# A change to a kernel

A Trainium2 kernel in raw Bass. Each change is traced through the code before it is run; then its result is given, and at the end why.

## The inputs

The reference program's inputs, by name, type and shape:

~~~text
x: float32 [32, 32, 512]
cond_128: float32 [32, 128]
fside_S_0: float32 [32]
L0_cond_weight: float32 [32, 8, 9]
L0_cond_c_weight: float32 [32, 128]
L0_ffn_gate_w: float32 [512, 8]
L0_ffn_up_w: float32 [512, 1024]
L0_ffn_down_w: float32 [1024, 512]
L0_ffn_fc1_w: float32 [512, 256]
L0_ffn_fc2_w: float32 [256, 512]
L0_ffn_expert_w: float32 [256, 256]
L0_ffn_ln_gamma: float32 [512]
L0_ffn_ln_beta: float32 [512]
L1_cond_W0: float32 [128, 128]
L1_cond_b0: float32 [128]
L1_cond_W1: float32 [128, 128]
L1_cond_b1: float32 [128]
L1_cond_W2: float32 [128, 8]
L1_cond_b2: float32 [8]
L1_cond_weight: float32 [8, 32, 32, 1]
L1_cond_bias_k: float32 [8, 32]
L1_ffn_W: float32 [512, 512]
L1_ffn_b: float32 [512]
L1_ffn_Wq: float32 [256, 512]
L1_ffn_Wk: float32 [256, 512]
L1_ffn_A: float32 [8, 16, 512]
L1_ffn_Bm: float32 [8, 512, 16]
~~~

## The kernel

This version passes the check below. Parts that the changes do not touch are left out, as marked.

~~~python
import math
from contextlib import ExitStack
import concourse.bass as bass
from concourse import mybir
F32 = mybir.dt.float32
F32R = mybir.dt.float32r
ALU = mybir.AluOpType
ACT = mybir.ActivationFunctionType
AX_X = mybir.AxisListType.X
P = 128
BANK = 512
def bass_adaln_ffn(
# ... lines 13 to 41 left out
):
    N, C, L = x.shape
    CD = cond_128.shape[1]
    INT = L0_ffn_up_w.shape[1]
    LAT = L0_ffn_fc1_w.shape[1]
    NE = L0_ffn_gate_w.shape[1]
    KT = L0_cond_weight.shape[2]
    CG = L0_cond_weight.shape[1]
    KE, CHID = L1_cond_W2.shape[1], L1_cond_W0.shape[1]
    E, R, _ = L1_ffn_A.shape
    DK = L1_ffn_Wq.shape[0] // E
    EPS = 1e-5
    SPT = P // C
    TILES = N // SPT
    HALVES = 2
    TPH = TILES // HALVES
    NPH = N // HALVES
    TOKH = TPH * P
    PH = L // P
    IC = INT // P
    LC = LAT // P
    G = C // CG
# ... lines 64 to 66 left out
    QKW = QW + HH
    NWIN = 3
    XW = P + 2
    NR = 3
# ... lines 71 to 74 left out
    with ExitStack() as ctx:
        def sb(name, shape, dt=F32, scope=ctx):
            return scope.enter_context(nc.sbuf_tensor(name, shape, dt))
        def sem(name):
            return ctx.enter_context(nc.semaphore(name))
        PS = ctx.enter_context(nc.psum_tensor("PS", [P, 8, BANK], F32))
        D = [PS[:, b, :] for b in range(4)]
        U = [PS[:, 4, :], PS[:, 5, :]]
        M = [PS[:, 6, :], PS[:, 7, :]]
        QK = [(U[0], U[1]), (M[0], M[1])]
        ident = sb("ident", [P, P])
        ones_r = sb("ones_r", [P, P], F32R)
        ones = sb("ones", [P, P])
        X = sb("X", [P, TILES, L])
        XS = sb("XS", [P, NPH, XW])
        wconv = sb("wconv", [P, NWIN, P])
        up_hi = sb("up_hi", [P, IC, PH, P], F32R)
        up_lo = sb("up_lo", [P, IC, PH, P], F32R)
        dn_hi = sb("dn_hi", [P, IC, L], F32R)
        dn_lo = sb("dn_lo", [P, IC, L], F32R)
# ... lines 95 to 97 left out
        ex_lo = sb("ex_lo", [P, LC, L], F32R)
        gate = sb("gate", [P, PH, NE])
        gate_hl = sb("gate_hl", [P, PH, P], F32R)
# ... lines 101 to 107 stand in the diff
        H_lo = sb("H_lo", [P, PH, TOKH], F32R)
        tf = sb("tf", [P, 2, PH, P])
        sbc = sb("sbc", [P, TOKH])
# ... lines 111 to 121 left out
        pr = sb("pr", [P, QW])
        hw = sb("hw", [P, P])
# ... lines 124 to 137 stand in the diff
            exraw = se("exraw", [P, LC, LAT])
            W0 = se("W0", [CD, CHID])
            W1 = se("W1", [CHID, CHID])
            W2 = se("W2", [CHID, KE])
            b0 = se("b0", [CHID, 1])
            b1 = se("b1", [CHID, 1])
            b2 = se("b2", [N, KE])
# ... lines 145 to 159 stand in the diff
        lat_hi = sb("lat_hi", [P, LC, TOKH], F32R)
        lat_lo = sb("lat_lo", [P, LC, TOKH], F32R)
        diag_hi, diag_lo = lat_hi[:, 0], lat_hi[:, 1]
        with ExitStack() as raw:
            up_raw = sb("up_raw", [P, PH, INT], F32, raw)
            dn_raw = sb("dn_raw", [P, IC, L], F32, raw)
            fc_raw = sb("fc_raw", [P, PH, LAT], F32, raw)
            fc2 = sb("fc2", [P, LC, L], F32, raw)
        qkT_hi = sb("qkT_hi", [P, PH, 2, QKW], F32R)
        qkT_lo = sb("qkT_lo", [P, PH, 2, QKW], F32R)
        wT_hi = sb("wT_hi", [P, PH, L], F32R)
        wT_lo = sb("wT_lo", [P, PH, L], F32R)
        bT_hi = sb("bT_hi", [P, L], F32R)
# ... lines 173 to 182 stand in the diff
        ld_fs = sem("ld_fs")
        ld_wc = sem("ld_wc")
        ld_x = [sem(f"ld_x{i}") for i in range(4)]
        ld_ex = sem("ld_ex")
        ld_fc2 = sem("ld_fc2")
        ld_up = [sem(f"ld_up{i}") for i in range(2)]
        ld_fc = sem("ld_fc")
# ... lines 190 to 195 stand in the diff
        ld_qk = sem("ld_qk")
        ld_ab = sem("ld_ab")
        s_ones = sem("s_ones")
        s_ident = sem("s_ident")
        s_zero = sem("s_zero")
# ... lines 201 to 209 stand in the diff
        s_B0p = sem("s_B0p")
        s_B0 = sem("s_B0")
        s_exTp = sem("s_exTp")
        s_exTh = sem("s_exTh")
        s_exT = sem("s_exT")
        s_fc2h = sem("s_fc2h")
# ... lines 216 to 219 left out
        s_c1p = sem("s_c1p")
        s_c1 = sem("s_c1")
        s_c2p = sem("s_c2p")
        s_c2 = sem("s_c2")
        s_lgp = sem("s_lgp")
        s_att = sem("s_att")
# ... lines 226 to 234 stand in the diff
        s_B1p = sem("s_B1p")
        s_B1 = sem("s_B1")
        s_uph = sem("s_uph")
# ... lines 238 to 245 left out
        xs_v = sem("xs_v")
        xs_a = sem("xs_a")
        s_conv = sem("s_conv")
        s_tf = sem("s_tf")
        s_Hh = sem("s_Hh")
        s_H = sem("s_H")
        s_gatez = sem("s_gatez")
        s_gateh = sem("s_gateh")
        s_gate = sem("s_gate")
# ... lines 255 to 271 left out
        s_relu = sem("s_relu")
        s_sq = sem("s_sq")
# ... lines 274 to 321 left out
        def wg_turned(g):
            flat = fc_raw[:].rearrange("p a b -> p (a b)") if g < G0 else qk_raw[:].rearrange("p c a q -> p (c a q)")
# ... lines 324 to 328 left out
        def groups_after(h, c):
            if h == 0:
                return [c - PH] if c >= PH else []
            return {4: [G0], 5: [G0 + 1, G0 + 2], 6: [G0 + 3, G0 + 4], 7: [G0 + 5]}.get(c, [])
        def conv_bank(T):
            return ((U[0], U[1], D[2], D[3]), (U[0], U[1], M[0], M[1]))[T // TPH][T % TPH]
        def mix_bank(T):
            return (M[T] if T < 2 else D[T % TPH]).rearrange("p (c t) -> p c t", c=PH)
        def bcast_mid(ap, n):
            return ap.unsqueeze(1).broadcast_to([ap.shape[0], n, *ap.shape[1:]])
        def down_done(eng, i):
            h, c = divmod(i, IC)
            if c == IC - 1:
                eng.wait_ge(s_ffn, TPH * (h + 1))
# ... lines 343 to 354 stand in the diff
            dst = XS[C * j:C * (j + 1), a * SPT:b * SPT, 1:1 + P]\
                .rearrange("p (t s) m -> p t s m", s=SPT)[:, :, s]
            if eng is nc.vector:
                return nc.vector.tensor_copy(dst, src)
            return nc.scalar.activation(dst, src, ACT.Copy)
        @block.sync
        def _(sp):
            def load_x(i):
                t0, t1 = XPARTS[i]
                sp.dma_start(X[:, t0:t1, :], xt_dram[:, t0:t1, :]).then_inc(ld_x[i], 16)
            load_x(0)
# ... lines 366 to 383 stand in the diff
            for i in range(2):
                cs = slice(i * IC // 2, (i + 1) * IC // 2)
                sp.dma_start(dn_raw[:, cs, :], dnv[:, cs, :]).then_inc(ld_dn[i], 16)
            load_x(3)
            sp.dma_start(gamma[:], L0_ffn_ln_gamma.partition_broadcast(P)).then_inc(ld_gb, 16)
            sp.dma_start(rowb[:], L0_ffn_ln_beta.partition_broadcast(P)).then_inc(ld_gb, 16)
            def load_blocks(dst, w, sem_):
                wv = w.rearrange("(j c) (p a r) -> a p c j r", c=C, p=PH, r=C)
                for a in range(PH):
                    for p in range(PH):
                        sp.dma_start(dst[C * a:C * (a + 1), p].rearrange("c (j r) -> c j r", r=C), wv[a, p])\
                            .then_inc(sem_, 16)
            for i, w in enumerate((L1_ffn_Wq, L1_ffn_Wk)):
                load_blocks(qk_raw[:, :, i], w, ld_qk)
            sp.wait_ge(s_conv, TILES)
            load_blocks(w_raw, L1_ffn_W, ld_w)
            sp.wait_ge(s_H, TILES)
# ... lines 401 to 407 left out
            sp.wait_ge(s_xb, TILES)
            sp.dma_start(rowb[:], L1_ffn_b.partition_broadcast(P)).then_inc(ld_b, 16)
            for T in range(TILES):
                sp.wait_ge(s_fin, T + 1)
                sp.dma_start(out_dram[:, T, :], X[:, T, :]).then_inc(s_out, 16)
            sp.wait_ge(s_out, 16 * TILES)
        @block.gpsimd
        def _(pool):
            nc.gpsimd.memset(ident[:], 0.0).then_inc(s_ident, 1)
            nc.gpsimd.memset(wc_pad[:], 0.0).then_inc(s_zero, 1)
            pool.wait_ge(s_ident, 1)
            nc.gpsimd.affine_select(out=ident[:], in_=ident[:], compare_op=ALU.not_equal, fill=1.0, base=0,
                                    pattern=[[-1, P]], channel_multiplier=1).then_inc(s_ident, 1)
            nc.gpsimd.memset(gmask[:], 1.0).then_inc(s_gmask, 1)
            pool.wait_ge(s_gmask, 1)
            nc.gpsimd.affine_select(out=gmask[:], in_=gmask[:], compare_op=ALU.is_ge, fill=0.0, base=0,
                                    pattern=[[-CG, G]], channel_multiplier=1).then_inc(s_gmask, 1)
            pool.wait_ge(s_gmask, 2)
            nc.gpsimd.affine_select(out=gmask[:], in_=gmask[:], compare_op=ALU.is_ge, fill=0.0, base=CG - 1,
# ... lines 427 to 435 stand in the diff
            pool.wait_ge(s_fc2h, 1)
            nc.gpsimd.tensor_tensor(fc2_lo, fc2[:], fc2_hi.bitcast(F32), ALU.subtract).then_inc(s_fc2, 1)
            pool.wait_ge(s_fch, 1)
            nc.gpsimd.tensor_tensor(fc_lo[:], fc_raw[:], fc_hi[:].bitcast(F32), ALU.subtract).then_inc(s_fc, 1)
            def split_dn(c):
                pool.wait_ge(s_dnh, c + 1)
                nc.gpsimd.tensor_tensor(dn_lo[:, c, :], dn_raw[:, c, :], dn_hi[:, c, :].bitcast(F32),
                                        ALU.subtract).then_inc(s_dn, 1)
# ... lines 444 to 447 left out
            for s in range(SPT):
                if s:
                    pool.wait_ge(s_BD, s)
                nc.gpsimd.tensor_copy(BD[C * s:C * (s + 1), :, C * s:C * (s + 1)],
                                      agg.rearrange("p o (t s) -> p s t o", s=SPT)[:, s]).then_inc(s_BD, 1)
            pool.wait_ge(s_BD, SPT)
            def add_beta(T):
# ... lines 455 to 462 stand in the diff
                pool.wait_ge(s_mv, T + 1)
                if T >= TPH:
                    pool.wait_ge(s_x1, T - TPH + 1)
                nc.gpsimd.tensor_scalar(ve[:, t:t + 1], mv[:, t, 1:2], EPS, 1.0, ALU.add, ALU.mult)\
# ... lines 467 to 469 left out
            def add_bias(h):
                for t in range(TPH):
                    T = h * TPH + t
                    pool.wait_ge(s_yp, T + 1)
                    nc.gpsimd.tensor_tensor(X[:, T, :], X[:, T, :], rowb[:], ALU.add).then_inc(s_x1b, 1)
# ... lines 475 to 490 left out
            for T in range(TPH, TILES):
# ... lines 492 to 496 left out
        def _(act):
            act.dma_start(wc_nat[:], L0_cond_weight).then_inc(ld_wc, 16)
            act.dma_start(cw_nat[:], L0_cond_c_weight).then_inc(ld_c, 16)
            act.wait_ge(s_ones, 1)
# ... lines 501 to 507 stand in the diff
            def split_dn(c):
                act.wait_ge(ld_dn[c // (IC // 2)], 16)
# ... lines 510 to 517 stand in the diff
                    act.wait_ge(s_sq, i)
                nc.scalar.activation(relu[:], U[i % 2], ACT.Relu).then_inc(s_relu, 1)
            def up_split(i):
# ... lines 521 to 523 left out
                nc.scalar.activation(R_hi[i % NR], U[i % 2], ACT.Copy).then_inc(s_Rh, 1)
            def scale_rows(h):
                act.wait_ge(s_sbp, h + 1)
                nc.scalar.activation(sbc[:], M[0], ACT.Copy).then_inc(s_sb, 1)
            def diag_low(h):
                act.wait_ge(s_suml, h + 1)
                for t in range(TPH):
                    last = nc.scalar.activation(diag_lo[:, t * P:(t + 1) * P], ident[:], ACT.Copy,
                                                scale=ssum_lo[:, t:t + 1].bitcast(F32))
                last.then_inc(s_diagl, 1)
            def gate_copy(h):
# ... lines 535 to 537 left out
                nc.scalar.activation(sbc[0:2 * NE, :], M[0][0:2 * NE, :], ACT.Copy).then_inc(s_gTs, 1)
            def lat_split(n):
                act.wait_ge(s_lats, n + 1)
                if n == 0:
                    act.wait_ge(s_BD, SPT)
                nc.scalar.activation(lat_hi[:, n % LC], M[(n + 1) % LC], ACT.Copy).then_inc(s_lath, 1)
            def group_split(g):
                act.wait_ge(s_wgt, g + 1)
# ... lines 546 to 585 stand in the diff
                    nc.scalar.activation(B1[:, i * BANK:(i + 1) * BANK], D[2 + i], ACT.Copy).then_inc(s_B1, 1)
            for h in range(HALVES):
                i0 = h * IC
                if h:
                    for t in range(TPH):
                        split_H(TPH + t)
# ... lines 592 to 639 left out
            def hw_split(T):
# ... lines 641 to 643 left out
                nc.scalar.activation(hwT_hi[:, T % 2], QK[T % 2][0][:, 0:P], ACT.Copy).then_inc(s_hwh, 1)
# ... lines 645 to 658 left out
            _, b, c, d = range(TILES - 4, TILES)
# ... lines 660 to 665 left out
            hw_split(d)
        @block.vector
# ... lines 668 to 693 stand in the diff
                dve.wait_ge(s_gp, h + 1)
                parts = M[1][:, 0:TPH * 2 * NE].rearrange("p (t v e) -> p t e v", t=TPH, v=2)
                nc.vector.reduce_sum(logit[:], parts, AX_X).then_inc(s_logit, 1)
                dve.wait_ge(s_logit, h + 1)
                for t in range(TPH):
                    last = nc.vector.max(top[:, t], logit[:, t])
                last.then_inc(s_top, 1)
                dve.wait_ge(s_top, h + 1)
                nc.vector.tensor_tensor(ssum[:].unsqueeze(2), top[:, :, 0:1], top[:, :, 1:2], ALU.add)\
# ... lines 703 to 706 left out
                nc.vector.tensor_tensor(ssum_lo[:], ssum[:], ssum_hi[:].bitcast(F32), ALU.subtract).then_inc(s_suml, 1)
                for t in range(TPH):
                    last = nc.vector.tensor_scalar(diag_hi[:, t * P:(t + 1) * P], ident[:],
                                                   ssum_hi[:, t:t + 1].bitcast(F32), None, ALU.mult)
                last.then_inc(s_diag, 1)
            def up_square(i):
                dve.wait_ge(s_relu, i + 1)
                nc.vector.tensor_tensor(U[i % 2], U[i % 2], relu[:], ALU.mult).then_inc(s_sq, 1)
            def up_split(i):
                dve.wait_ge(s_Rh, i + 1)
                nc.vector.tensor_tensor(R_lo[i % NR], U[i % 2], R_hi[i % NR].bitcast(F32),
                                        ALU.subtract).then_inc(s_R, 1)
            def lat_scale(n):
# ... lines 720 to 722 left out
                nc.vector.tensor_tensor(b, b, sbc[:], ALU.mult).then_inc(s_lats, 1)
# ... lines 724 to 742 left out
            def norm_stats(T):
                dve.wait_ge(s_ffn, T + 1)
                nc.vector.bn_stats(st6[:, T % 2], D[T % TPH]).then_inc(s_bn, 1)
# ... lines 746 to 752 left out
                nc.vector.scalar_tensor_tensor(D[T % TPH], D[T % TPH], mv[:, T % TPH, 0:1], gamma[:],
                                               ALU.subtract, ALU.mult).then_inc(s_cen, 1)
            def norm_apply(T):
# ... lines 756 to 758 left out
                nc.vector.scalar_tensor_tensor(X[:, T, :], D[T % TPH], rstd[:, T % TPH:T % TPH + 1], X[:, T, :],
                                               ALU.mult, ALU.add).then_inc(s_x1, 1)
            nc.vector.memset(ones[:], 1.0).then_inc(s_ones, 1)
# ... lines 762 to 764 left out
            nc.vector.tensor_tensor(
                wc_pad[:, PH - 1:PH - 1 + KT, :].rearrange("p k (g i) -> p k g i", g=G),
# ... lines 767 to 797 stand in the diff
            dve.wait_ge(s_att, 1)
# ... lines 799 to 829 stand in the diff
                    nc.vector.transpose(agg[:, b * (C // 2):(b + 1) * (C // 2), :].rearrange("i o n -> i (o n)"),
                                        D[b][0:C, :]).then_inc(s_agg, 1)
            for h in range(HALVES):
                i0 = h * IC
                if h:
# ... lines 835 to 839 left out
                    add_ctx(TPH)
                    norm_apply(2)
                    split_H(TPH)
                    for T in range(TPH + 1, TILES):
                        add_ctx(T)
                        split_H(T)
                    norm_stats(3)
# ... lines 847 to 853 stand in the diff
                    turn_agg()
                up_square(i0 + 1)
                up_split(i0 + 1)
                if h == 0:
                    split_up(5)
                up_square(i0 + 2)
                up_split(i0 + 2)
                for n in range(LC):
                    if h == 0:
                        split_up(6 + n)
# ... lines 864 to 872 left out
            def y_bias(T):
                dve.wait_ge(s_yp, T + 1)
                b = mix_bank(T)
                nc.vector.tensor_tensor(b, b, bcast_mid(B1[:, T * P:(T + 1) * P], PH), ALU.add).then_inc(s_yb, 1)
            def y_split(T):
                hs = slice(T % TPH * P, (T % TPH + 1) * P)
                dve.wait_ge(s_Yh, T + 1)
                nc.vector.tensor_tensor(H_lo[:, :, hs], mix_bank(T), H_hi[:, :, hs].bitcast(F32),
                                        ALU.subtract).then_inc(s_Y, 1)
# ... lines 882 to 891 left out
            def weigh(T):
# ... lines 893 to 898 left out
                for a in range(2):
                    last = nc.vector.scalar_tensor_tensor(
# ... lines 901 to 955 left out
        def _(pe):
# ... lines 957 to 960 left out
            def conv(T):
                if T == TPH:
                    pe.wait_ge(s_R, IC)
# ... lines 964 to 980 stand in the diff
                last.then_inc(s_gT, 1)
# ... lines 982 to 990 stand in the diff
                last.then_inc(s_gp, 1)
            def up(i, part=None):
                h, c = divmod(i, IC)
                if h == 0:
                    pe.wait_ge(s_up, c + 1)
                if part is None:
# ... lines 997 to 1003 stand in the diff
                    last = mm3(U[i % 2][:, part], up_hi[:, c, p], up_lo[:, c, p], H_hi[:, p, part],
                               H_lo[:, p, part], p == 0, p == PH - 1)
                if part.stop == TOKH:
                    last.then_inc(s_upp, 1)
            def scale_rows(h):
                pe.wait_ge(s_diag, h + 1)
                pe.wait_ge(s_diagl, h + 1)
                nc.tensor.matmul(M[0], ones_r[:], diag_hi, start=True, stop=False)
                nc.tensor.matmul(M[0], ones_r[:], diag_lo, start=False, stop=True).then_inc(s_sbp, 1)
            def latent(n):
# ... lines 1014 to 1020 left out
                for p in range(PH):
                    last = mm3(M[(n + 1) % LC], fc_hi[:, p, c * P:(c + 1) * P], fc_lo[:, p, c * P:(c + 1) * P],
                               H_hi[:, p], H_lo[:, p], p == 0, p == PH - 1)
                last.then_inc(s_latp, 1)
            def down(i):
# ... lines 1026 to 1029 left out
                for t in range(TPH):
# ... lines 1031 to 1037 left out
                    last = mm3(D[t], R_hi[i % NR][:, ts], R_lo[i % NR][:, ts], dn_hi[:, c], dn_lo[:, c],
# ... lines 1039 to 1049 left out
            def mix(T):
# ... lines 1051 to 1059 left out
                for p in range(PH):
                    last = nc.tensor.matmul(mix_bank(T)[:, p, :], X[:, T, p * P:(p + 1) * P], BD[:, T],
                                            start=True, stop=True)
                last.then_inc(s_yp, 1)
            def qk(T):
# ... lines 1065 to 1070 left out
                for a in range(2):
                    for p in range(PH):
                        last = mm3(QK[T % 2][a][:, 0:QKW], H_hi[:, p, ts], H_lo[:, p, ts],
                                   qkT_hi[:, p, a], qkT_lo[:, p, a], p == 0, p == PH - 1)
                last.then_inc(s_qkp, 1)
# ... lines 1076 to 1081 left out
            def turn_hw(T):
                pe.wait_ge(s_hw, T + 1)
                nc.tensor.transpose(QK[T % 2][0][:, 0:P], hw[:], ident[:]).then_inc(s_hwp, 1)
            def combine(T):
                pe.wait_ge(s_hwT, T + 1)
                mm3(D[T % TPH], hwT_hi[:, T % 2], hwT_lo[:, T % 2], bT_hi[:], bT_lo[:], False, True)\
                    .then_inc(s_res, 1)
            def turn_expert():
                pe.wait_ge(ld_ex, 16)
                for mc in range(LC):
                    for lc in range(LC):
# ... lines 1093 to 1098 stand in the diff
                for p in range(PH):
                    k0 = PH - 1 + PH * a - p
                    last = nc.tensor.transpose(M[1][:, a * P + p * C:a * P + (p + 1) * C],
                                               wc_pad[:, k0:k0 + PH, :].rearrange("p k c -> p (k c)"),
                                               ident[0:C, 0:C])
            last.then_inc(s_wcT, 1)
# ... lines 1105 to 1135 stand in the diff
                    last = mm3(D[lc], exT_hi[:, mc, ms], exT_lo[:, mc, ms], fc2_hi[:, mc], fc2_lo[:, mc],
                               mc == 0, mc == LC - 1)
                last.then_inc(s_E2p, 1)
# ... lines 1139 to 1167 stand in the diff
                    up(i, slice(0, TOKH // 2))
                if h == 0:
                    turn_att()
                up(h * IC, slice(TOKH // 2, TOKH))
# ... lines 1172 to 1174 left out
                up(h * IC + 1, slice(TOKH // 2, TOKH))
# ... lines 1176 to 1240 left out
~~~

## The check

Each version is built for the chip and then run in the instruction-level simulator with its race detector on. The run must end, and the outputs must be finite and agree with the reference within bounds. A version can fail by a data race, a semaphore race, a deadlock, NaN or inf, wrong values, a read of memory that it has not written, or a refusal by the build. The simulator fills memory that was never written with NaN and refuses most reads of bytes that still belong to an earlier tile.

## Change 1, to the kernel above

~~~diff
--- before.py
+++ after.py
@@ -101,7 +101,7 @@
         logit = sb("logit", [P, TPH, NE])
         gamma = sb("gamma", [P, L])
         rowb = sb("rowb", [P, L])
-        B0 = sb("B0", [P, N * C])
+        B0 = sb("B0", [P, TOKH])
         B1 = sb("B1", [P, N * C])
         BD = sb("BD", [P, TILES, P])
         H_hi = sb("H_hi", [P, PH, TOKH], F32R)
@@ -124,14 +124,21 @@
         hwT_hi = sb("hwT_hi", [P, 2, P], F32R)
         hwT_lo = sb("hwT_lo", [P, 2, P], F32R)
         sm = sb("sm", [P, 2, 4, E])
+        aggb_hl = sb("aggb_hl", [2 * N, C], F32R)
+        attT3 = sb("attT3", [96, N], F32R)
+        attT2 = sb("attT2", [KE, 2, N])
+        turn2 = sb("turn2", [2 * N, N])
+        bk = sb("bk", [KE, C])
         with ExitStack() as early:
             def se(name, shape):
                 return sb(name, shape, F32, early)
             c_nat = se("c_nat", [N, CD])
             cw_nat = se("cw_nat", [C, CD])
-            cT = se("cT", [CD, N])
+            cT = se("cT", [CD, 2, N])
+            rows = se("rows", [2 * N, C])
+            rows_hl = sb("rows_hl", [2 * N, C], F32R, early)
             cwT = se("cwT", [CD, C])
-            fsb = se("fsb", [P, C])
+            fsb = se("fsb", [2 * N, C])
             wc_nat = se("wc_nat", [C, CG, KT])
             wc_pad = se("wc_pad", [C, NWIN * PH + PH - 1, C])
             gmask = se("gmask", [C, G])
@@ -145,15 +152,13 @@
             h1 = se("h1", [CHID, N])
             h2 = se("h2", [CHID, N])
             att = se("att", [N, 4, KE])
-            attT = se("attT", [KE, N])
-            bk = se("bk", [KE, C])
+            att3 = se("att3", [N, 3, 32])
         relu = sb("relu", [P, TOKH])
         ring = sb("ring", [P, NR - 1, 2, TOKH], F32R)
         with ExitStack() as later:
-            wk = sb("wk", [KE, C, C], F32, later)
-            prod1 = sb("prod1", [KE, N, C], F32, later)
-            prod0 = sb("prod0", [CD, N, C], F32, later)
-            agg = prod0[0:C]
+            wk = sb("wk", [96, C, C], F32, later)
+            wk3 = sb("wk3", [96, C, C], F32R, later)
+            agg = sb("agg", [C, N, C], F32, later)
         ring_last = sb("ring_last", [P, 2, TOKH], F32R)
         R_hi = [ring[:, 0, 0], ring[:, 1, 0], ring_last[:, 0]]
         R_lo = [ring[:, 0, 1], ring[:, 1, 1], ring_last[:, 1]]
@@ -173,10 +178,9 @@
         bT_lo = sb("bT_lo", [P, L], F32R)
         w_raw = XS[:].rearrange("p n w -> p (n w)")[:, 0:PH * L].rearrange("p (c l) -> p c l", c=PH)
         tflat = tf[:].rearrange("p a b c -> p (a b c)")
+        fold = up_hi[0:2 * N, IC - 2:IC].rearrange("k c p q -> k (c p q)").rearrange("k (n o) -> k n o", o=C)
         a_raw = tflat[:, 0:L].rearrange("p (c q) -> p c q", c=PH)
         b_raw = tflat[:, L:2 * L]
-        prod0_hi, prod0_lo = (t[:, 0:2, :].rearrange("p a b -> p (a b)") for t in (H_hi, H_lo))
-        prod1_hi, prod1_lo = (dn_lo[0:KE, i:i + 2, :].rearrange("p a b -> p (a b)") for i in (4, 6))
         fc2_hi, fc2_lo = dn_lo[:, 4:6, :], dn_lo[:, 6:8, :]
         exT_hi, exT_lo = (t.rearrange("p (c m) -> p c m", c=LC) for t in (ex_lo[:, 0, :], ex_lo[:, 1, :]))
         ld_c = sem("ld_c")
@@ -190,6 +194,7 @@
         ld_gate = sem("ld_gate")
         ld_dn = [sem(f"ld_dn{i}") for i in range(2)]
         ld_cond = sem("ld_cond")
+        ld_wk = sem("ld_wk")
         ld_gb = sem("ld_gb")
         ld_b = sem("ld_b")
         ld_w = sem("ld_w")
@@ -201,9 +206,17 @@
         s_gmask = sem("s_gmask")
         s_cTp = sem("s_cTp")
         s_cT = sem("s_cT")
-        s_prod0 = sem("s_prod0")
-        s_prod0h = sem("s_prod0h")
-        s_prod0s = sem("s_prod0s")
+        s_turn2 = sem("s_turn2")
+        s_ctxp = sem("s_ctxp")
+        s_ctx = sem("s_ctx")
+        s_rows = sem("s_rows")
+        s_att3 = sem("s_att3")
+        s_wkz = sem("s_wkz")
+        s_wkh = sem("s_wkh")
+        s_wk = sem("s_wk")
+        s_aggbp = sem("s_aggbp")
+        s_aggb = sem("s_aggb")
+        s_rowsb = sem("s_rowsb")
         s_wcp = sem("s_wcp")
         s_wcT = sem("s_wcT")
         s_wconv = sem("s_wconv")
@@ -226,9 +239,7 @@
         s_aexp = sem("s_aexp")
         s_aTp = sem("s_aTp")
         s_aT = sem("s_aT")
-        s_prod1 = sem("s_prod1")
-        s_prod1h = sem("s_prod1h")
-        s_prod1s = sem("s_prod1s")
+        s_aTl = sem("s_aTl")
         s_AGp = sem("s_AGp")
         s_agg = sem("s_agg")
         s_BD = sem("s_BD")
@@ -343,12 +354,13 @@
             else:
                 eng.wait_ge(s_down, h * (IC - 1) + c + 1)
         XPARTS = [(0, 1), (1, 2), (2, TPH), (TPH, TILES)]
-        def phase_copies(eng, t0, t1):
-            for s in range(SPT):
-                for j in range(PH):
-                    if (PH * s + j < 10) == (eng is nc.vector):
-                        last = phase_copy(eng, s, j, t0, t1)
-            return last
+        XV = [10, 10, 8, 10]
+        def xs_ready(T, s):
+            if T < 2:
+                return {0: [(xs_v, 2 * T + 1)], 2: [(xs_v, 2 * T + 2), (xs_a, T + 1)]}.get(s, [])
+            if T == 2:
+                return [[(xs_v, 5)], [(xs_v, 6)], [(xs_a, 3)], [(xs_a, 4)]][s]
+            return [(xs_v, 7), (xs_a, 5)] if T == TPH and s == 0 else []
         def phase_copy(eng, s, j, t0, t1):
             src = X[C * s:C * (s + 1), t0:t1, :].rearrange("p t (m j) -> p t m j", j=PH)[:, :, :, j]
             a, b = t0 % TPH, (t1 - 1) % TPH + 1
@@ -366,18 +378,21 @@
             sp.dma_start(c_nat[:], cond_128).then_inc(ld_c, 16)
             load_x(1)
             load_x(2)
-            sp.dma_start(fsb[:], fside_S_0.partition_broadcast(P)).then_inc(ld_fs, 16)
+            sp.dma_start(fsb[:], fside_S_0.partition_broadcast(2 * N)).then_inc(ld_fs, 16)
             sp.dma_start(exraw[:], L0_ffn_expert_w.rearrange("(c p) m -> p c m", p=P)).then_inc(ld_ex, 16)
+            sp.dma_start(fc2[:], L0_ffn_fc2_w.rearrange("(c p) l -> p c l", p=P)).then_inc(ld_fc2, 16)
+            sp.dma_start(gate[:], L0_ffn_gate_w.rearrange("(m p) e -> m p e", p=PH)).then_inc(ld_gate, 16)
+            upv = L0_ffn_up_w.rearrange("(m p) i -> m p i", p=PH)
+            sp.dma_start(up_raw[:, :, 0:INT // 2], upv[:, :, 0:INT // 2]).then_inc(ld_up[0], 16)
             for dst, src in ((W0, L1_cond_W0), (W1, L1_cond_W1), (W2, L1_cond_W2), (bk, L1_cond_bias_k)):
                 sp.dma_start(dst[:], src).then_inc(ld_cond, 16)
             for dst, src in ((b0, L1_cond_b0), (b1, L1_cond_b1)):
                 sp.dma_start(dst[:], src.rearrange("(p a) -> p a", a=1)).then_inc(ld_cond, 16)
             sp.dma_start(b2[:], L1_cond_b2.partition_broadcast(N)).then_inc(ld_cond, 16)
-            sp.dma_start(wk[:], L1_cond_weight.rearrange("k o i a -> k o (i a)")).then_inc(ld_cond, 16)
-            sp.dma_start(fc2[:], L0_ffn_fc2_w.rearrange("(c p) l -> p c l", p=P)).then_inc(ld_fc2, 16)
-            sp.dma_start(gate[:], L0_ffn_gate_w.rearrange("(m p) e -> m p e", p=PH)).then_inc(ld_gate, 16)
-            upv = L0_ffn_up_w.rearrange("(m p) i -> m p i", p=PH)
-            sp.dma_start(up_raw[:, :, 0:INT // 2], upv[:, :, 0:INT // 2]).then_inc(ld_up[0], 16)
+            sp.wait_ge(s_wkz, 1)
+            for b in range(3):
+                sp.dma_start(wk[32 * b:32 * b + KE], L1_cond_weight.rearrange("k o i a -> k o (i a)"))\
+                    .then_inc(ld_wk, 16)
             sp.dma_start(fc_raw[:], L0_ffn_fc1_w.rearrange("(m p) i -> m p i", p=PH)).then_inc(ld_fc, 16)
             sp.dma_start(up_raw[:, :, INT // 2:INT], upv[:, :, INT // 2:INT]).then_inc(ld_up[1], 16)
             dnv = L0_ffn_down_w.rearrange("(c p) l -> p c l", p=P)
@@ -427,9 +442,15 @@
                                     pattern=[[CG, G]], channel_multiplier=-1).then_inc(s_gmask, 1)
             nc.gpsimd.memset(XS[:, :, 0:1], 0.0)
             nc.gpsimd.memset(XS[:, :, XW - 1:XW], 0.0).then_inc(s_zero, 1)
-            pool.wait_ge(s_cT, 1)
-            nc.gpsimd.tensor_tensor(prod0[:], bcast_mid(cwT[:], N), cT[:].unsqueeze(2).broadcast_to([CD, N, C]),
-                                    ALU.mult).then_inc(s_prod0, 1)
+            nc.gpsimd.memset(turn2[:], 0.0).then_inc(s_turn2, 1)
+            nc.gpsimd.memset(att3[:], 0.0).then_inc(s_att3, 1)
+            pool.wait_ge(s_turn2, 1)
+            nc.gpsimd.affine_select(out=turn2[:], in_=turn2[:], compare_op=ALU.not_equal, fill=1.0, base=0,
+                                    pattern=[[-1, N]], channel_multiplier=1).then_inc(s_turn2, 1)
+            pool.wait_ge(s_turn2, 2)
+            nc.gpsimd.affine_select(out=turn2[:], in_=turn2[:], compare_op=ALU.not_equal, fill=1.0, base=-N,
+                                    pattern=[[-1, N]], channel_multiplier=1).then_inc(s_turn2, 1)
+            nc.gpsimd.memset(wk[:], 0.0).then_inc(s_wkz, 1)
             nc.gpsimd.memset(nhalf[:], -0.5)
             nc.gpsimd.memset(gate_hl[:].bitcast(mybir.dt.uint32), 0).then_inc(s_gatez, 1)
             nc.gpsimd.memset(BD[:], 0.0).then_inc(s_zero, 1)
@@ -455,8 +476,8 @@
                 if T == 0:
                     pool.wait_ge(ld_gb, 32)
                 if T % TPH == 0:
-                    pool.wait_ge(xs_v, 3 + T // TPH)
-                    pool.wait_ge(xs_a, 3 + T // TPH)
+                    pool.wait_ge(xs_v, 6 + T // TPH)
+                    pool.wait_ge(xs_a, 4 + T // TPH)
                 nc.gpsimd.tensor_tensor(X[:, T, :], X[:, T, :], rowb[:], ALU.add).then_inc(s_xb, 1)
             def norm_scale(T):
                 t = T % TPH
@@ -501,7 +522,16 @@
             nc.scalar.activation(ones_r[:], ones[:], ACT.Copy).then_inc(s_ones, 1)
             def shift_copies(i):
                 act.wait_ge(ld_x[i], 16)
-                phase_copies(nc.scalar, *XPARTS[i]).then_inc(xs_a, 1)
+                for q in range(XV[i], SPT * PH):
+                    s, j = divmod(q, PH)
+                    last = phase_copy(nc.scalar, s, j, *XPARTS[i])
+                    if i == 0 and q == 13:
+                        act.wait_ge(s_wcT, 1)
+                        nc.scalar.activation(wconv[:].rearrange("p a q -> p (a q)"), M[1][:, 0:NWIN * P], ACT.Copy)\
+                            .then_inc(s_wconv, 1)
+                    if i == 2 and q == 11:
+                        last.then_inc(xs_a, 1)
+                last.then_inc(xs_a, 1)
             def split_up(c):
                 act.wait_ge(ld_up[c // (IC // 2)], 16)
                 nc.scalar.activation(up_hi[:, c], up_raw[:, :, c * P:(c + 1) * P], ACT.Copy).then_inc(s_uph, 1)
@@ -510,8 +540,15 @@
                 nc.scalar.activation(dn_hi[:, c, :], dn_raw[:, c, :], ACT.Copy).then_inc(s_dnh, 1)
             def split_H(T):
                 t = T % TPH
-                act.wait_ge(s_tf, T + 1)
-                nc.scalar.activation(H_hi[:, :, t * P:(t + 1) * P], tf[:, T % 2], ACT.Copy).then_inc(s_Hh, 1)
+                hs = slice(t * P, (t + 1) * P)
+                if T < TPH:
+                    act.wait_ge(s_conv, T + 1)
+                    nc.scalar.activation(H_hi[:, :, hs].rearrange("m p (n o) -> m p n o", o=C),
+                                         conv_bank(T).rearrange("m (n p o) -> m p n o", n=SPT, p=PH),
+                                         ACT.Copy).then_inc(s_Hh, 1)
+                    return
+                act.wait_ge(s_tf, T - TPH + 1)
+                nc.scalar.activation(H_hi[:, :, hs], tf[:, T % 2], ACT.Copy).then_inc(s_Hh, 1)
             def up_relu(i):
                 act.wait_ge(s_upp, i + 1)
                 if i:
@@ -546,40 +583,41 @@
                 nc.scalar.activation(wg_dst(g, True), wg_turned(g), ACT.Copy).then_inc(s_wgh, 1)
             for i in range(3):
                 shift_copies(i)
-            act.wait_ge(s_prod0, 1)
-            nc.scalar.activation(prod0_hi, prod0[:].rearrange("d n o -> d (n o)"), ACT.Copy).then_inc(s_prod0h, 1)
+            act.wait_ge(ld_fc2, 16)
+            nc.scalar.activation(fc2_hi, fc2[:], ACT.Copy).then_inc(s_fc2h, 1)
             act.wait_ge(s_exTp, 1)
             nc.scalar.activation(exT_hi.rearrange("p c m -> p (c m)"), M[1], ACT.Copy).then_inc(s_exTh, 1)
-            act.wait_ge(ld_fc2, 16)
-            nc.scalar.activation(fc2_hi, fc2[:], ACT.Copy).then_inc(s_fc2h, 1)
-            act.wait_ge(ld_cond, 16 * 8)
+            split_H(0)
+            split_up(0)
+            act.wait_ge(ld_cond, 16 * 7)
             act.wait_ge(s_c1p, 1)
             nc.scalar.activation(h1[:], M[0][:, 0:N], ACT.Gelu, bias=b0[:, 0:1]).then_inc(s_c1, 1)
-            split_H(0)
-            split_up(0)
+            split_H(1)
+            split_H(2)
+            split_up(1)
             act.wait_ge(s_c2p, 1)
             nc.scalar.activation(h2[:], M[0][:, 0:N], ACT.Gelu, bias=b1[:, 0:1]).then_inc(s_c2, 1)
-            split_H(1)
-            split_up(1)
-            split_H(2)
+            split_H(3)
+            act.wait_ge(ld_wk, 48)
+            nc.scalar.activation(wk3[:], wk[:], ACT.Copy).then_inc(s_wkh, 1)
             act.wait_ge(s_att, 3)
             nc.scalar.activation(att[:, 2, :], att[:, 1, :], ACT.Exp, accum_out=att[:, 3, 0:1]).then_inc(s_aexp, 1)
-            split_H(3)
+            act.wait_ge(ld_gate, 16)
+            act.wait_ge(s_gatez, 1)
+            nc.scalar.activation(gate_hl[:, :, 0:NE], gate[:], ACT.Copy).then_inc(s_gateh, 1)
             for i in range(LC):
                 act.wait_ge(s_E2p, i + 1)
                 nc.scalar.activation(ex_hi[:, i, :], D[i], ACT.Copy).then_inc(s_E2h, 1)
+            act.wait_ge(s_B0p, 1)
+            nc.scalar.activation(B0[:], M[1], ACT.Copy).then_inc(s_B0, 1)
             act.wait_ge(s_aTp, 1)
-            nc.scalar.activation(attT[:], M[0][0:KE, 0:N], ACT.Copy).then_inc(s_aT, 1)
-            act.wait_ge(ld_gate, 16)
-            act.wait_ge(s_gatez, 1)
-            nc.scalar.activation(gate_hl[:, :, 0:NE], gate[:], ACT.Copy).then_inc(s_gateh, 1)
+            nc.scalar.activation(attT3[:], M[0][0:96, 0:N], ACT.Copy).then_inc(s_aT, 1)
+            nc.scalar.activation(attT2[:], bcast_mid(M[0][0:KE, 0:N], 2), ACT.Copy).then_inc(s_aT, 1)
             act.wait_ge(ld_fc, 16)
             nc.scalar.activation(fc_hi[:], fc_raw[:], ACT.Copy).then_inc(s_fch, 1)
             split_up(2)
             split_up(3)
             split_up(4)
-            act.wait_ge(s_prod1, 1)
-            nc.scalar.activation(prod1_hi, prod1[:].rearrange("k n o -> k (n o)"), ACT.Copy).then_inc(s_prod1h, 1)
             def make_B1():
                 for i in range(2):
                     act.wait_ge(s_B1p, i + 1)
@@ -668,26 +706,37 @@
         def _(dve):
             def shift_copies(i):
                 dve.wait_ge(ld_x[i], 16)
-                phase_copies(nc.vector, *XPARTS[i]).then_inc(xs_v, 1)
+                for q in range(XV[i]):
+                    s, j = divmod(q, PH)
+                    last = phase_copy(nc.vector, s, j, *XPARTS[i])
+                    if (i < 2 and q == 7) or (i == 2 and q == 3):
+                        last.then_inc(xs_v, 1)
+                last.then_inc(xs_v, 1)
             def split_up(c):
                 dve.wait_ge(s_uph, c + 1)
                 nc.vector.tensor_tensor(up_lo[:, c], up_raw[:, :, c * P:(c + 1) * P], up_hi[:, c].bitcast(F32),
                                         ALU.subtract).then_inc(s_up, 1)
             def add_ctx(T):
                 dve.wait_ge(s_conv, T + 1)
-                if T == 0:
-                    dve.wait_ge(s_B0, 2)
-                if T >= 2:
+                if T == TPH:
+                    dve.wait_ge(s_B0, 1)
+                if T >= TPH + 2:
                     dve.wait_ge(s_H, T - 1)
                 nc.vector.tensor_tensor(
                     tf[:, T % 2].rearrange("m p (n o) -> m n p o", o=C),
                     conv_bank(T).rearrange("m (n p o) -> m n p o", n=SPT, p=PH),
-                    B0[:, T * P:(T + 1) * P].rearrange("m (n o) -> m n o", o=C).unsqueeze(2)
+                    B0[:, (T - TPH) * P:(T - TPH + 1) * P].rearrange("m (n o) -> m n o", o=C).unsqueeze(2)
                     .broadcast_to([P, SPT, PH, C]), ALU.add).then_inc(s_tf, 1)
             def split_H(T):
                 t = T % TPH
                 dve.wait_ge(s_Hh, T + 1)
                 hs = slice(t * P, (t + 1) * P)
+                if T < TPH:
+                    nc.vector.tensor_tensor(H_lo[:, :, hs].rearrange("m p (n o) -> m p n o", o=C),
+                                            conv_bank(T).rearrange("m (n p o) -> m p n o", n=SPT, p=PH),
+                                            H_hi[:, :, hs].bitcast(F32).rearrange("m p (n o) -> m p n o", o=C),
+                                            ALU.subtract).then_inc(s_H, 1)
+                    return
                 nc.vector.tensor_tensor(H_lo[:, :, hs], tf[:, T % 2], H_hi[:, :, hs].bitcast(F32),
                                         ALU.subtract).then_inc(s_H, 1)
             def gate_sum(h):
@@ -767,31 +816,32 @@
                 wc_nat[:].rearrange("p i k -> p k i").unsqueeze(2).broadcast_to([C, KT, G, CG]),
                 gmask[:].unsqueeze(1).unsqueeze(3).broadcast_to([C, KT, G, CG]), ALU.mult).then_inc(s_wcp, 1)
             shift_copies(0)
-            dve.wait_ge(s_wcT, 1)
-            nc.vector.tensor_copy(wconv[:].rearrange("p a q -> p (a q)"), M[1][:, 0:NWIN * P]).then_inc(s_wconv, 1)
             dve.wait_ge(s_cTp, 1)
-            nc.vector.tensor_copy(cT[:], M[0][:, 0:N])
+            nc.vector.tensor_copy(cT[:], bcast_mid(M[0][:, 0:N], 2))
             nc.vector.tensor_copy(cwT[:], M[0][:, N:N + C]).then_inc(s_cT, 1)
             shift_copies(1)
             shift_copies(2)
-            dve.wait_ge(s_prod0h, 1)
-            nc.vector.tensor_tensor(prod0_lo, prod0[:].rearrange("d n o -> d (n o)"), prod0_hi.bitcast(F32),
-                                    ALU.subtract).then_inc(s_prod0s, 1)
+            def fold_rows(hl):
+                return nc.vector.tensor_tensor(fold, bcast_mid(hl[:].bitcast(F32), N),
+                                               turn2[:].unsqueeze(2).broadcast_to([2 * N, N, C]), ALU.mult)
+            dve.wait_ge(ld_fs, 16)
+            dve.wait_ge(s_ctxp, 1)
+            nc.vector.tensor_tensor(rows[:], M[0][0:2 * N, 64:64 + C], fsb[:], ALU.add).then_inc(s_ctx, 1)
+            dve.wait_ge(s_ctx, 1)
+            nc.vector.tensor_copy(rows_hl[:], rows[:]).then_inc(s_ctx, 1)
+            dve.wait_ge(s_ctx, 2)
+            nc.vector.tensor_tensor(rows_hl[N:2 * N], rows[N:2 * N], rows_hl[N:2 * N].bitcast(F32),
+                                    ALU.subtract).then_inc(s_ctx, 1)
+            dve.wait_ge(s_ctx, 3)
+            dve.wait_ge(s_turn2, 3)
+            fold_rows(rows_hl).then_inc(s_rows, 1)
             dve.wait_ge(s_exTh, 1)
             nc.vector.tensor_tensor(exT_lo.rearrange("p c m -> p (c m)"), M[1],
                                     exT_hi.rearrange("p c m -> p (c m)").bitcast(F32), ALU.subtract).then_inc(s_exT, 1)
-            dve.wait_ge(ld_fs, 16)
-            for i in range(2):
-                dve.wait_ge(s_B0p, i + 1)
-                nc.vector.tensor_tensor(B0[:, i * BANK:(i + 1) * BANK].rearrange("p (n o) -> p n o", o=C),
-                                        D[i].rearrange("p (n o) -> p n o", o=C), bcast_mid(fsb[:], BANK // C),
-                                        ALU.add).then_inc(s_B0, 1)
-            add_ctx(0)
-            add_ctx(1)
             split_H(0)
             split_up(0)
-            add_ctx(2)
             split_H(1)
+            split_H(2)
             split_up(1)
             dve.wait_ge(s_lgp, 1)
             nc.vector.tensor_tensor(att[:, 0, :], M[0][0:N, 0:KE], b2[:], ALU.add).then_inc(s_att, 1)
@@ -799,31 +849,38 @@
             nc.vector.reduce_max(att[:, 3, 1:2], att[:, 0, :], AX_X).then_inc(s_att, 1)
             dve.wait_ge(s_att, 2)
             nc.vector.tensor_scalar(att[:, 1, :], att[:, 0, :], att[:, 3, 1:2], None, ALU.subtract).then_inc(s_att, 1)
-            add_ctx(3)
-            split_H(2)
+            split_H(3)
+            dve.wait_ge(s_wkh, 1)
+            nc.vector.tensor_tensor(wk3[32:64], wk[32:64], wk3[32:64].bitcast(F32), ALU.subtract).then_inc(s_wk, 1)
             dve.wait_ge(s_aexp, 1)
             nc.vector.reciprocal(att[:, 3, 2:3], att[:, 3, 0:1]).then_inc(s_att, 1)
             dve.wait_ge(s_att, 4)
-            nc.vector.tensor_scalar(att[:, 0, :], att[:, 2, :], att[:, 3, 2:3], None, ALU.mult).then_inc(s_att, 1)
-            split_H(3)
+            dve.wait_ge(s_att3, 1)
+            nc.vector.tensor_scalar(att3[:, :, 0:KE], bcast_mid(att[:, 2, :], 3), att[:, 3, 2:3], None, ALU.mult)\
+                .then_inc(s_att, 1)
+            dve.wait_ge(s_gateh, 1)
+            nc.vector.tensor_tensor(gate_hl[:, :, NE:2 * NE], gate[:], gate_hl[:, :, 0:NE].bitcast(F32),
+                                    ALU.subtract).then_inc(s_gate, 1)
             dve.wait_ge(s_E2p, LC)
             for i in range(LC):
                 dve.wait_ge(s_E2h, i + 1)
                 nc.vector.tensor_tensor(ex_lo[:, i, :], D[i], ex_hi[:, i, :].bitcast(F32),
                                         ALU.subtract).then_inc(s_E2, 1)
-            dve.wait_ge(s_gateh, 1)
-            nc.vector.tensor_tensor(gate_hl[:, :, NE:2 * NE], gate[:], gate_hl[:, :, 0:NE].bitcast(F32),
-                                    ALU.subtract).then_inc(s_gate, 1)
             dve.wait_ge(s_aT, 1)
-            nc.vector.tensor_tensor(prod1[:], bcast_mid(bk[:], N), attT[:].unsqueeze(2).broadcast_to([KE, N, C]),
-                                    ALU.mult).then_inc(s_prod1, 1)
+            nc.vector.tensor_tensor(attT3[64:96], M[0][64:96, 0:N], attT3[64:96].bitcast(F32),
+                                    ALU.subtract).then_inc(s_aTl, 1)
             split_up(2)
             split_up(3)
             split_up(4)
-            def split_prod1():
-                dve.wait_ge(s_prod1h, 1)
-                nc.vector.tensor_tensor(prod1_lo, prod1[:].rearrange("k n o -> k (n o)"), prod1_hi.bitcast(F32),
-                                        ALU.subtract).then_inc(s_prod1s, 1)
+            def fold_aggb():
+                dve.wait_ge(s_aggbp, 1)
+                nc.vector.tensor_copy(aggb_hl[:], D[2][0:2 * N, 0:C]).then_inc(s_aggb, 1)
+                dve.wait_ge(s_aggb, 1)
+                nc.vector.tensor_tensor(aggb_hl[N:2 * N], D[2][N:2 * N, 0:C], aggb_hl[N:2 * N].bitcast(F32),
+                                        ALU.subtract).then_inc(s_aggb, 1)
+                dve.wait_ge(s_aggb, 2)
+                dve.wait_ge(s_B0p, 1)
+                fold_rows(aggb_hl).then_inc(s_rowsb, 1)
             def turn_agg():
                 dve.wait_ge(s_AGp, 1)
                 for b in range(2):
@@ -847,7 +904,7 @@
                     norm_apply(3)
                 up_square(i0)
                 if h == 0:
-                    split_prod1()
+                    fold_aggb()
                 up_split(i0)
                 gate_sum(h)
                 if h == 0:
@@ -964,17 +1021,29 @@
                 if T == TPH + 2:
                     pe.wait_ge(s_lat, LC)
                 for s in range(SPT):
+                    for sem_, n in xs_ready(T, s):
+                        pe.wait_ge(sem_, n)
                     for a in range(NWIN):
                         last = nc.tensor.matmul(conv_bank(T)[:, s * P:(s + 1) * P],
                                                 XS[:, T % TPH * SPT + s, a:a + P], wconv[:, a],
-                                                start=(a == 0), stop=(a == NWIN - 1))
-                last.then_inc(s_conv, 1)
+                                                start=(a == 0 and (T >= TPH or s == 0)),
+                                                stop=(T >= TPH and a == NWIN - 1))
+                if T >= TPH:
+                    last.then_inc(s_conv, 1)
+            def conv_bias(T):
+                if T == 0:
+                    pe.wait_ge(s_ones, 2)
+                    pe.wait_ge(s_rows, 1)
+                nc.tensor.matmul(conv_bank(T).rearrange("m (n p o) -> m n p o", n=SPT, p=PH), ones_r[0:2 * N, :],
+                                 fold[:, T * SPT:(T + 1) * SPT, :].unsqueeze(2).broadcast_to([2 * N, SPT, PH, C]),
+                                 start=False, stop=True).then_inc(s_conv, 1)
             def gate_rows(h):
                 if h == 0:
                     pe.wait_ge(s_gate, 1)
-                    pe.wait_ge(s_aT, 1)
+                    pe.wait_ge(s_aT, 2)
+                    pe.wait_ge(s_aTl, 1)
                 else:
-                    pe.wait_ge(s_tf, TPH + 3)
+                    pe.wait_ge(s_tf, 3)
                 for p in range(PH):
                     nc.tensor.matmul(M[0], gate_hl[:, p], H_hi[:, p], start=(p == 0), stop=False)
                     last = nc.tensor.matmul(M[0], gate_hl[:, p], H_lo[:, p], start=False, stop=(p == PH - 1))
@@ -982,9 +1051,9 @@
             def gate_logits(h):
                 pe.wait_ge(s_gTs, h + 1)
                 if h == 0:
-                    pe.wait_ge(s_exT, 1)
+                    pe.wait_ge(s_B0, 1)
                 else:
-                    pe.wait_ge(s_tf, TILES)
+                    pe.wait_ge(s_tf, TPH)
                 for t in range(TPH):
                     last = nc.tensor.transpose(M[1][:, t * 2 * NE:(t + 1) * 2 * NE],
                                                sbc[0:2 * NE, t * P:(t + 1) * P], ident[0:2 * NE, 0:2 * NE])
@@ -997,7 +1066,8 @@
                     part = slice(0, TOKH)
                 if c < 2:
                     pe.wait_ge(s_H, TPH * h + part.stop // P)
-                    pe.wait_ge(s_tf, TPH * h + c + 1)
+                    if h:
+                        pe.wait_ge(s_tf, c + 1)
                 if i >= 2:
                     pe.wait_ge(s_R, i - 1)
                 for p in range(PH):
@@ -1093,6 +1163,11 @@
                         last = nc.tensor.transpose(M[1][:, mc * LAT + lc * P:mc * LAT + (lc + 1) * P],
                                                    exraw[:, lc, mc * P:(mc + 1) * P], ident[:])
                 last.then_inc(s_exTp, 1)
+            def warm(n):
+                for _ in range(n):
+                    nc.tensor.matmul(D[0][:, 0:P], ones[:], ones[:], start=True, stop=True)
+            pe.wait_ge(s_ones, 1)
+            warm(7)
             pe.wait_ge(s_ident, 2)
             pe.wait_ge(s_wcp, 1)
             for a in range(NWIN):
@@ -1105,31 +1180,27 @@
             pe.wait_ge(ld_c, 32)
             nc.tensor.transpose(M[0][:, 0:N], c_nat[:], ident[0:N, 0:N])
             nc.tensor.transpose(M[0][:, N:N + C], cw_nat[:], ident[0:C, 0:C]).then_inc(s_cTp, 1)
+            warm(2)
             pe.wait_ge(s_wconv, 1)
             pe.wait_ge(s_zero, 2)
-            for t in range(2):
-                pe.wait_ge(xs_v, t + 1)
-                pe.wait_ge(xs_a, t + 1)
-                conv(t)
+            conv(0)
+            pe.wait_ge(s_cT, 1)
+            nc.tensor.matmul(M[0][0:2 * N, 64:64 + C], cT[:].rearrange("d a n -> d (a n)"), cwT[:],
+                             start=True, stop=True).then_inc(s_ctxp, 1)
+            conv(1)
             turn_expert()
-            pe.wait_ge(s_ones, 2)
-            pe.wait_ge(s_prod0s, 1)
-            for i in range(2):
-                bs = slice(i * BANK, (i + 1) * BANK)
-                nc.tensor.matmul(D[i], ones_r[:], prod0_hi[:, bs], start=True, stop=False)
-                nc.tensor.matmul(D[i], ones_r[:], prod0_lo[:, bs], start=False, stop=True).then_inc(s_B0p, 1)
-            pe.wait_ge(ld_cond, 16 * 8)
-            pe.wait_ge(s_cT, 1)
-            nc.tensor.matmul(M[0][:, 0:N], W0[:], cT[:], start=True, stop=True).then_inc(s_c1p, 1)
-            pe.wait_ge(xs_v, 3)
-            pe.wait_ge(xs_a, 3)
             conv(2)
+            pe.wait_ge(s_ctx, 1)
+            pe.wait_ge(ld_cond, 16 * 7)
+            nc.tensor.matmul(M[0][:, 0:N], W0[:], cT[:, 0], start=True, stop=True).then_inc(s_c1p, 1)
+            for t in range(3):
+                conv_bias(t)
             conv(3)
+            conv_bias(3)
             pe.wait_ge(s_c1, 1)
             nc.tensor.matmul(M[0][:, 0:N], W1[:], h1[:], start=True, stop=True).then_inc(s_c2p, 1)
             pe.wait_ge(s_exT, 1)
             pe.wait_ge(s_fc2, 1)
-            pe.wait_ge(s_B0, 2)
             for lc in range(LC):
                 for mc in range(LC):
                     ms = slice(lc * P, (lc + 1) * P)
@@ -1139,29 +1210,32 @@
                 if lc == 0:
                     pe.wait_ge(s_c2, 1)
                     nc.tensor.matmul(M[0][0:N, 0:KE], h2[:], W2[:], start=True, stop=True).then_inc(s_lgp, 1)
+            nc.tensor.matmul(M[1], ones_r[0:2 * N, :], fold[:, N // 2:N, :].rearrange("k n o -> k (n o)"),
+                             start=True, stop=True).then_inc(s_B0p, 1)
             def turn_att():
                 pe.wait_ge(s_att, 5)
-                nc.tensor.transpose(M[0][0:KE, 0:N], att[:, 0, :], ident[0:N, 0:N]).then_inc(s_aTp, 1)
+                nc.tensor.transpose(M[0][0:96, 0:N], att3[:].rearrange("n b k -> n (b k)"), ident[0:N, 0:N])\
+                    .then_inc(s_aTp, 1)
             def mixing():
-                pe.wait_ge(s_aT, 1)
+                pe.wait_ge(s_aT, 2)
+                pe.wait_ge(s_aTl, 1)
+                pe.wait_ge(s_wk, 1)
                 pe.wait_ge(s_E2, LC)
-                wf = wk[:].rearrange("k o i -> k (o i)")
+                wf = wk3[:].rearrange("k o i -> k (o i)")
+                nc.tensor.matmul(D[2][0:2 * N, 0:C], attT2[:].rearrange("k a n -> k (a n)"), bk[:],
+                                 start=True, stop=True).then_inc(s_aggbp, 1)
                 for b in range(2):
-                    last = nc.tensor.matmul(D[b][0:N, :], attT[:], wf[:, b * BANK:(b + 1) * BANK],
+                    last = nc.tensor.matmul(D[b][0:N, :], attT3[:], wf[:, b * BANK:(b + 1) * BANK],
                                             start=True, stop=True)
                 last.then_inc(s_AGp, 1)
             def mixing_bias():
-                pe.wait_ge(s_prod1s, 1)
-                pe.wait_ge(s_tf, TPH)
+                pe.wait_ge(s_rowsb, 1)
+                flat = fold.rearrange("k n o -> k (n o)")
                 for i in range(2):
-                    bs = slice(i * BANK, (i + 1) * BANK)
-                    nc.tensor.matmul(D[2 + i], ones_r[0:KE, :], prod1_hi[:, bs], start=True, stop=False)
-                    nc.tensor.matmul(D[2 + i], ones_r[0:KE, :], prod1_lo[:, bs], start=False, stop=True)\
-                        .then_inc(s_B1p, 1)
+                    nc.tensor.matmul(D[2 + i], ones_r[0:2 * N, :], flat[:, i * BANK:(i + 1) * BANK],
+                                     start=True, stop=True).then_inc(s_B1p, 1)
             for h in range(HALVES):
                 if h:
-                    pe.wait_ge(xs_v, 4)
-                    pe.wait_ge(xs_a, 4)
                     for t in range(TPH):
                         conv(TPH + t)
                 for i in (h * IC, h * IC + 1):
~~~

### Trace

1. The diff in order.
   - `B0` shrinks to TOKH columns. `aggb_hl`, `attT3`, `attT2`, `turn2` and `bk` are persistent; `rows`, `rows_hl` and `att3` go in `early`.
   - `later` now holds `wk`, `wk3` and `agg`. `fold` aliases `up_hi` chunks IC-2 and IC-1. `xs_v`/`xs_a` get finer counts.
   - sync: loads are reordered, and `wk` is loaded three times after `s_wkz`.
   - pool: builds `turn2`, zeroes `att3` and `wk`; `prod0` goes.
   - ACT/DVE: the wconv copy moves to ACT; `split_H` for T<4 reads the conv bank directly; new hi/lo splits appear.
   - PE: conv banks of the first half stay open until `conv_bias`; `warm` writes D[0]; ctx goes to M[0] columns 64:96; the B0 product goes to M[1]; mixing uses K=96 and D[2].

2. Sizes. `SPT * PH` is 16 phases, B0 had two banks, so N*C=1024. With P=128 this fits C=32, SPT=4, PH=4, N=32, TILES=8, TPH=4, TOKH=512. `fold` is two chunks of 4*128 words, 1024 = N*C, on partitions 0:64. Persistent growth is 128+128+256+128+128=768 bytes against 2048 freed in B0, so space is no question.

3. Do the shift counts match? DVE: part 0 increments at q=7 and q=9 (1, 2), part 1 gives 3, 4, part 2 at q=3 and q=7 (5, 6), part 3 gives 7. ACT: 1, 2, then q=11 and q=15 (3, 4), then 5. `xs_ready(0, 0)` wants `xs_v` 1, samples 0 and 1; `(0, 2)` wants 2 and `xs_a` 1, the remainder. T=1 wants 3, then 4 and 2. T=2 asks 5, 6, 3, 4 per sample, and that part also holds T=3. T=4 wants 7 and 5. `add_beta` wants 6/4 and 7/5. All agree.

4. Does the open accumulation work? For T=0, `start` is set only at s=0, a=0. It clears the bits of bank U[0]; sample 1 writes columns 128:256 without start, finds bits clear and overwrites, then adds. The Trainium skill's PSUM page states this clear-bank, overwrite-where-clear rule. `conv_bias` then adds with `start=False` over all 512 columns. No other matmul touches U[0], U[1], D[2], D[3] meanwhile: warm uses D[0], ctx M[0], experts M[1].

5. Is the bias right? `rows` is c·cw plus `fsb` on 64 rows, since cT is doubled. `rows_hl[32:64]` becomes the low part. `turn2` has ones at p=n and p=n+32, so a column of ones sums hi+lo for sample n. The order (n p o) with a zero step over p equals the old `add_ctx` broadcast. DVE steps are chained by `s_ctx` 1, 2, 3 and `s_turn2` 3.

6. M[0] reuse. Transposes fill columns 0:64; DVE copies them, `s_cT`; PE waits for that before ctx. DVE reads ctx, `s_ctx` 1, and PE waits for it before the W0 matmul. M[1]: ACT's wconv copy precedes `s_wconv`, which PE waits on before conv(0), hence before `turn_expert`. The B0 product follows `s_exT`, and `gate_logits(0)` waits on `s_B0` 1.

7. Is `fold` rewritten too early? `fold_aggb` waits on `s_B0p`, issued after all four `conv_bias` on the in-order PE. `mixing_bias` waits on `s_rowsb`. The later writer is ACT's `split_up(6)`, which must follow the `mixing_bias` reads; its call stands in lines left out. `make_B1` on ACT waits on `s_B1p`, but its position relative to that call is not printed.

8. Renumbered `s_tf`: only T=4..7 now increment, to 1..4. `add_ctx(6)` waits on `s_H` 5, the release of slot 0. `gate_rows(1)` wants 3 (M[0] is conv_bank(6)) and `gate_logits(1)` wants 4. For h=0, `up(0)` and `up(1)` wait on `s_H` 2 at least; DVE's split follows ACT's through `s_Hh`, so both readers of U[0], U[1] are finished.

9. The attention turn. `att3` pads are zeroed before `s_att3`; `s_att` reaches 5 at its write. ACT writes `attT3`, `s_aT` 1, then `attT2`. DVE at `s_aT` 1 reads M[0][64:96] while ACT may still read M[0][0:KE]. Is that a bank conflict? The partitions are quadrant 2 against quadrant 0 (KE fits the 32-row slots), and the skill's PSUM page says different quadrants of one bank run clean. `gate_rows(0)` waits on both `s_aT` 2 and `s_aTl`.

10. Mixing product: attT3 rows hi, hi, lo; wk3 rows hi, lo, hi, so three terms result. `wk` is zeroed, `s_wkz`, loaded thrice, `ld_wk` 48, so no unwritten pad enters. D[2] is rewritten only after `s_E2` LC, which follows DVE's split_H(3).

11. Overlays. `wk3` sits where `prod1` sat, under `lat_hi`; each is 4 KiB a partition. DVE writes `diag_hi` in `gate_sum(0)` after `s_gp`. `mixing` reads wk3 on PE; whether it precedes `gate_logits(0)` in the PE stream is in omitted lines. If it does, in-order completion closes it. `agg` lies under `lat_lo`, still behind `s_BD`. `att3` in `early` is last read by `turn_att`, before the second half of up(0), so `s_upp` 1 orders the first relu write. `bk` and `attT3`, read later by mixing, are outside `early`.

12. Removed waits. `shift_copies(3)` needs conv(0..3) finished: ACT's split_H(3) waits on `s_conv` 4, and DVE's follows `s_Hh` 4. `mixing_bias` lost `s_tf` TPH, but `s_rowsb` follows DVE's split_H(3), which covers D[3]. E2 lost `s_B0` 2, but D[0] now holds only warm output and D[1] nothing.

13. Deadlock? ACT split_H(0) needs conv_bias(0), which needs `s_rows` (DVE before its `s_exTh` wait) and seven cond loads: 4+2+1=7, issued before the `s_wkz` wait. `s_c1`, `s_c2`, `s_lgp`, `s_att`, `s_aexp` alternate consistently; `s_wkh` precedes `s_aexp` on both sides. `s_wkz` depends only on pool's own chain.

14. Forecast: no printed line yields a fault. The riskiest accesses are `fold` in up_hi and `wk3` under lat_hi, whose final ordering is partly unprinted; the riskiest printed one, the shared M[0] read, closes on quadrants through `attT3[64:96]` against `M[0][0:KE, 0:N]`. A pass is expected, with a data race as the main alternative.

Verdict before the run: it passes the check (chance of passing: 70 in 100).

### Result

The version passed the check.

## Why change 1 passed

A near version failed with a data race:

~~~text
RaceCondition: Single-core race (core 0)
WRITE(aggb_hl) without proper synchronization with prior op READ(relu) which is DVE instruction #57, but this WRITE is only synchronized with DVE instructions through #53.
Prior Instruction I-747 : DVE TensorTensor wait:S[s_relu]>=1 out=[dt.float32@PS_set+2048:[[4096, 128], [1, 512]]] in=[dt.float32@PS_set+2048:[[4096, 128], [1, 512]], dt.float32@relu_set:[[512, 128], [1, 512]]] op=AluOpType.mult  update:S[s_sq]++1
Current Instruction I-749 : DVE TensorCopy wait:S[s_aggbp]>=1 out=[dt.float32r@aggb_hl_set:[[32, 64], [1, 32]]] in=[dt.float32@PS_set+1024:[[4096, 64], [1, 32]]]  update:S[s_aggb]++1
~~~

From that version to this one:

~~~diff
--- before.py
+++ after.py
@@ -125,4 +125,9 @@
         hwT_lo = sb("hwT_lo", [P, 2, P], F32R)
         sm = sb("sm", [P, 2, 4, E])
+        aggb_hl = sb("aggb_hl", [2 * N, C], F32R)
+        attT3 = sb("attT3", [96, N], F32R)
+        attT2 = sb("attT2", [KE, 2, N])
+        turn2 = sb("turn2", [2 * N, N])
+        bk = sb("bk", [KE, C])
         with ExitStack() as early:
             def se(name, shape):
@@ -131,8 +136,6 @@
             cw_nat = se("cw_nat", [C, CD])
             cT = se("cT", [CD, 2, N])
-            turn2 = se("turn2", [2 * N, N])
             rows = se("rows", [2 * N, C])
             rows_hl = sb("rows_hl", [2 * N, C], F32R, early)
-            aggb_hl = sb("aggb_hl", [2 * N, C], F32R, early)
             cwT = se("cwT", [CD, C])
             fsb = se("fsb", [2 * N, C])
@@ -151,7 +154,4 @@
             att = se("att", [N, 4, KE])
             att3 = se("att3", [N, 3, 32])
-            attT3 = sb("attT3", [96, N], F32R, early)
-            attT2 = se("attT2", [KE, 2, N])
-            bk = se("bk", [KE, C])
         relu = sb("relu", [P, TOKH])
         ring = sb("ring", [P, NR - 1, 2, TOKH], F32R)
~~~

The place most likely to break was the scratch that outlives `early`. Once the `with` block ends, `relu` and `ring` take over its bytes. `fold_aggb` runs between `up_square(i0)` and `up_split(i0)`, when `relu` is already live, and writes `aggb_hl`; `fold_rows` then reads `turn2`.

In the near version `aggb_hl` was allocated with scope `early`. Its message pairs DVE's read of `relu` (I-747, the `mult` that raises `s_sq`) with DVE's copy into `aggb_hl` (I-749), which waits only on `s_aggbp` and is synchronized with DVE through #53, while the read is #57. These two DVE instructions, with no wait on `s_sq`, no other covering wait and no drain between them, count as unordered when they share bytes.

Here `aggb_hl = sb("aggb_hl", [2 * N, C], F32R)` stands before `early`, so it shares no bytes with `relu`. `turn2`, `attT3`, `attT2` and `bk`, also used that late, moved with it. `att3` stays in `early`: its last reader is `turn_att`, issued on PE before the second half of `up(0)`, whose `s_upp` ACT awaits before writing `relu`.

The rule comes from the message and the code's scopes: on DVE, as here, bytes reused under another name need a covering wait or an explicit drain even on one engine.

On a chip. No chip run of this version is shown, and a pass in the simulator leaves that open.

The trace in hindsight. The forecast was right. Step 11 decided it in part: it orders `att3` before `relu` and notes "`bk` and `attT3`, read later by mixing, are outside `early`". It does not name `aggb_hl`, the buffer that raced in the near version, nor `turn2`, as late accesses; step 1 only lists both as persistent.

Step 3 holds in "`(0, 2)` wants 2 and `xs_a` 1, the remainder": with `XV[0]` 10, `xs_v` 2 covers phases 8 and 9, and `xs_a` 1 covers 10 to 15, so the pair together is the remainder, as the step says.

Steps 7 and 11 rested on left-out lines for `split_up(6)` against the `mixing_bias` reads of `fold`, and for `mixing` against `gate_logits(0)`. The pass settles both for the simulator only.

To carry over. When a change adds scratch to a scope whose bytes later buffers reuse, list each buffer's last write and read and compare them with the first use of the new tenant, on the same engine too, because queue order did not satisfy the race detector here.
